# A change to a kernel

A Trainium2 kernel in raw Bass. Each change is traced through the code before it is run; then its result is given, and at the end why.

## The inputs

The reference program's inputs, by name, type and shape:

~~~text
x: float32 [4096, 128]
adj: float32 [4096, 4096]
L0_gnn_W: float32 [128, 256]
L0_gnn_b: float32 [128]
L1_gnn_W: float32 [128, 128]
L1_gnn_b: float32 [128]
L2_gnn_W_msg: float32 [128, 128]
L2_gnn_b_msg: float32 [128]
L2_gnn_W_ih: float32 [384, 128]
L2_gnn_W_hh: float32 [384, 128]
L2_gnn_b_ih: float32 [384]
L2_gnn_b_hh: float32 [384]
L3_gnn_W1: float32 [128, 128]
L3_gnn_b1: float32 [128]
L3_gnn_W2: float32 [128, 128]
L3_gnn_b2: float32 [128]
~~~

## The kernel

This version passes the check below. Parts that the changes do not touch are left out, as marked.

~~~python
import concourse.bass as bass
from concourse import mybir
from contextlib import ExitStack
P = 128
N = 4096
BLK = 512
TPB = BLK // P
NB = N // BLK
NT = N // P
LAYERS = 5
SLOTS = 4
UNITS = 2 * NB
UK = TPB // 2
STAGED = 4
TOPK = 4
GSLOTS = 4
(IDENT, W_SELF, W_NEIGH, W_L1, W_MSG, W_IR, W_IZ, W_IN, W_HR, W_HZ, W_HN, W_LAP1, W_LAP2,
 ROW_L1, ROW_LAP1, ROW_LAP2) = range(16)
(C_L0, C_MSG, C_IR, C_IZ, C_IN, C_HR, C_HZ, C_HN) = range(8)
PACK = 16 * P + 8
class Steps:
    def __init__(self, eng, sem):
        self.eng, self.sem, self.base, self.n = eng, sem, 0, 0
    def add(self, ins):
        ins.then_inc(self.sem, 1)
        self.n += 1
    def value(self):
        return self.base + self.n
    def settle(self):
        self.eng.wait_ge(self.sem, self.value())
    def turn(self, base):
        self.base, self.n = base, 0
def loaded_value(q, m):
    return 16 * (NB // SLOTS * q + m // SLOTS + 1)
def gnn_stack(nc, x_in, at_in, pack_in, scaled_rows, out):
    fp32, bf16, u32 = mybir.dt.float32, mybir.dt.bfloat16, mybir.dt.uint32
    ALU, ACT = mybir.AluOpType, mybir.ActivationFunctionType
    ctx = ExitStack()
    with ctx:
        def sb(name, shape, dt=fp32):
            return ctx.enter_context(nc.sbuf_tensor(name, shape, dt))
        def sem(name):
            return ctx.enter_context(nc.semaphore(name))
        r32 = mybir.dt.float32r
        place = [(nc.sbuf_base + 31) // 32 * 32]
        def at(name, shape, dt, offset):
            return nc.alloc_sbuf_tensor_at(name, shape, dt, offset=offset)
        def take(name, kib):
            place[0] += kib * 1024
            ctx.enter_context(nc.sbuf_tensor(name, [P, kib * 256], fp32))
            return place[0] - kib * 1024
        even, odd_at = take("area_even", 32), take("area_odd", 32)
        G_hi = [at("G_even_hi", [P, NB, TPB, P], r32, even), at("G_odd_hi", [P, NB, TPB, P], r32, odd_at)]
        G_lo = [at("G_even_lo", [P, NB, TPB, P], r32, even + 16384),
                at("G_odd_lo", [P, NB, TPB, P], r32, odd_at + 16384)]
        G_first = at("G_first", [P, NB, TPB, P], fp32, even)
        scores = [at(f"scores{n}", [P, N], fp32, even + 16384 * n) for n in range(2)]
        near = at("near", [P, NB, TPB, P], fp32, even)
        landing = at("landing", [P, GSLOTS, TOPK, P], fp32, even + 16384)
        X = sb("X", [P, NB, TPB, P])
        G_last = sb("G_last", [P, NB, TPB, P])
        HT = sb("HT", [P, NB, BLK])
        ring = sb("ring", [P, SLOTS, TPB, BLK])
        A_hi = sb("A_hi", [P, STAGED, UK, BLK], r32)
        A_lo = sb("A_lo", [P, STAGED, UK, BLK], r32)
        pack = sb("pack", [P, PACK])
        colsum = sb("colsum", [P, TPB, BLK])
        gate_z = colsum[:, 2, :]
        cand = colsum[:, 3, :]
        rows_T = sb("rows_T", [P, BLK])
        gate_z = colsum[:, 2, :]
        cand = colsum[:, 3, :]
        nat = sb("nat", [P, TPB, P])
        hn = sb("hn", [P, TPB, P])
        gate_r = hn[:, :, :].rearrange("p t f -> p (t f)")
        hTs = sb("hTs", [P, BLK])
        stats = sb("stats", [P, TPB, 6])
        meanvar = sb("meanvar", [P, TPB, 2])
# ... lines 79 to 86 left out
        neg_sq = sb("neg_sq", [P, NT])
        sq_aug = colsum[0:3, :, :].bitcast(bf16).rearrange("p t (b n) -> p (t b) n", n=BLK)
        part_hi = sb("part_hi", [3, BLK], bf16)
        part_mid = sb("part_mid", [3, BLK], bf16)
# ... lines 91 to 105 left out
        ps = ctx.enter_context(nc.psum_tensor("ps", [P, 8, BLK], fp32))
        TB, GB, AUX = 2, 3, 4
        w = lambda i: pack[:, i * P:(i + 1) * P]
        col = lambda i: pack[:, 16 * P + i:16 * P + i + 1]
        ident = w(IDENT)
        flat = lambda t, b: t[:, b, :, :].rearrange("p t f -> p (t f)")
        pack_loaded, consts_set = sem("pack_loaded"), sem("consts_set")
        x_loaded = [sem(f"x_loaded{b}") for b in range(NB)]
        at_loaded = [sem(f"at_loaded{s}") for s in range(SLOTS)]
        used, summed = sem("used"), sem("summed")
        upper_ready, lower_ready = sem("upper_ready"), sem("lower_ready")
        unit_used = sem("unit_used")
        rowsT_ready, nat_full = sem("rowsT_ready"), sem("nat_full")
        stats_ready, std_ready, hn_ready = sem("stats_ready"), sem("std_ready"), sem("hn_ready")
        hT_full, hTs_ready, g_full, g_ready = sem("hT_full"), sem("hTs_ready"), sem("g_full"), sem("g_ready")
        ghi_ready = sem("ghi_ready")
        raw_full, raw_ready = sem("raw_full"), sem("raw_ready")
        colsum_ready, degree_full = sem("colsum_ready"), sem("degree_full")
        pair_ready, root_ready, inv_ready = sem("pair_ready"), sem("root_ready"), sem("inv_ready")
        v_ready, ss_ready, ssmax_ready, norm_ready = sem("v_ready"), sem("ss_ready"), sem("ssmax_ready"), sem("norm_ready")
        gates_full, rz_ready, t_ready, n_ready, u_ready = (
            sem("gates_full"), sem("rz_ready"), sem("t_ready"), sem("n_ready"), sem("u_ready"))
        z_ready, zT_full, z2_ready, sqrow_full, aug_ready = (
            sem("z_ready"), sem("zT_full"), sem("z2_ready"), sem("sqrow_full"), sem("aug_ready"))
        ztile_ready, half_full, half_out, scanned = sem("ztile_ready"), sem("half_full"), sem("half_out"), sem("scanned")
        negsq_ready = sem("negsq_ready")
        clamp_ready, dist_ready, simil_ready, deg2_ready, root2_ready = (
            sem("clamp_ready"), sem("dist_ready"), sem("simil_ready"), sem("deg2_ready"), sem("root2_ready"))
        last_ready, lasthi_ready, lastlo_ready = sem("last_ready"), sem("lasthi_ready"), sem("lastlo_ready")
        rows_stored = sem("rows_stored")
        gathered = [sem(f"gathered{s}") for s in range(GSLOTS)]
        picks_ready = sem("picks_ready")
        weighted, x_final, out_stored = sem("weighted"), sem("x_final"), sem("out_stored")
        bias_ready, dve_step, act_step = sem("bias_ready"), sem("dve_step"), sem("act_step")
        SPARES = 8
        spare = sb("spare", [P, 3 * SPARES])
        holds = [0]
        def hold(eng, semaphore, value):
            eng.wait_ge(semaphore, value)
            if isinstance(value, int):
                return
            holds[0] += 1
            at = lambda e: spare[:, e * SPARES + holds[0] % SPARES:e * SPARES + holds[0] % SPARES + 1]
            if eng is nc.vector:
                nc.vector.memset(at(0), 0.0)
            elif eng is nc.scalar:
                nc.scalar.activation(at(1), ones[:, :], ACT.Copy)
            else:
                nc.gpsimd.tensor_tensor(at(2), ones[:, :], ones[:, :], ALU.add)
        block = ctx.enter_context(nc.Block())
        @block.sync
        def _(sp):
            sp.dma_start(pack[:, :], pack_in).then_inc(pack_loaded, 16)
            for b in range(NB):
                sp.dma_start(X[:, b, :, :], x_in[:, b, :, :]).then_inc(x_loaded[b], 16)
            def load_block(q, summing, splitting):
                for m in range(NB):
                    last = NB * q + m - SLOTS
                    if not isinstance(q, int) or last >= 0:
                        if summing or (m < SLOTS and not splitting):
                            sp.wait_ge(used, last + 1)
                            sp.wait_ge(summed, last + 1)
                        else:
                            sp.wait_ge(lower_ready, 2 * (last + 1 - NB * NB))
                    sp.dma_start(ring[:, m % SLOTS, :, :], at_in[q % NB, m, :, :, :])\
                        .then_inc(at_loaded[m % SLOTS], 16)
            load_block(0, True, False)
            with sp.Fori(1, NB) as q:
                load_block(q, True, False)
            load_block(NB, False, False)
            with sp.Fori(NB + 1, LAYERS * NB) as q:
                load_block(q, False, True)
        @block.tensor
        def _(pe):
            mm = nc.tensor.matmul
            def first_block(b, after):
                acc = ps[:, b % 2, :]
                if isinstance(b, int):
                    pe.wait_ge(hTs_ready, 1)
                else:
                    pe.wait_ge(rowsT_ready, b - 1)
                mm(acc, w(W_SELF), HT[:, b, :], start=True, stop=False)
                for m in range(NB):
                    if isinstance(b, int):
                        pe.wait_ge(g_ready, m + 1)
                    pe.wait_ge(at_loaded[m % SLOTS], loaded_value(b, m))
                    for k in range(TPB):
                        last = mm(acc, G_first[:, m, k, :], ring[:, m % SLOTS, k, :],
                                  start=False, stop=(m == NB - 1 and k == TPB - 1))
                    last.then_inc(used, 1)
                    if m in after:
                        after[m]()
            def split_block(p, b, after):
                q = NB * p + b
                odd = 1 if p == 4 else p % 2
                acc = ps[:, b % 2, :]
                pe.wait_ge(rowsT_ready, q - 1)
                for u in range(UNITS):
                    m = u // 2
                    if isinstance(b, int) and u % 2 == 0:
                        if p < 4:
                            pe.wait_ge(g_ready, NB * p + m + 1)
                        else:
                            pe.wait_ge(lastlo_ready, m + 1)
                    pe.wait_ge(lower_ready, UNITS * (q - NB) + u + 1)
                    for k in range(UK):
                        kk = u % 2 * UK + k
                        hi, lo = A_hi[:, u % STAGED, k, :], A_lo[:, u % STAGED, k, :]
                        mm(acc, G_hi[odd][:, m, kk, :], hi, start=(u == 0 and k == 0), stop=False)
                        mm(acc, G_hi[odd][:, m, kk, :], lo, start=False, stop=False)
                        last = mm(acc, G_lo[odd][:, m, kk, :], hi, start=False,
                                  stop=(u == UNITS - 1 and k == UK - 1))
                    last.then_inc(unit_used, 1)
                    if u in after:
                        after[u]()
            def to_natural(p, b):
                q = NB * p + b
                if p == 2:
                    pe.wait_ge(u_ready, b + 1)
                    src = cand
                else:
                    pe.wait_ge(rowsT_ready, q + 1)
                    src = rows_T
                if p == 3 and not (isinstance(b, int) and b == 0):
                    pe.wait_ge(z2_ready, b)
                elif p == 4:
                    if not (isinstance(b, int) and b == 0):
                        pe.wait_ge(x_final, b)
                else:
                    pe.wait_ge(hTs_ready, q + NB)
                for n in range(TPB):
                    last = nc.tensor.transpose(ps[:, TB, n * P:(n + 1) * P], src[:, n * P:(n + 1) * P], ident)
                last.then_inc(nat_full, 1)
            def h_transposes(h):
                pe.wait_ge(hn_ready, h + 1)
                if not (isinstance(h, int) and h == 0):
                    pe.wait_ge(hTs_ready, h)
                for n in range(TPB):
                    last = nc.tensor.transpose(ps[:, TB, n * P:(n + 1) * P], hn[:, n, :], ident)
                last.then_inc(hT_full, 1)
            def operand(h, weight, raw=None):
                pe.wait_ge(hTs_ready, h + 1)
                if not (isinstance(h, int) and h == 0):
                    pe.wait_ge(g_ready, h)
                for n in range(TPB):
                    last = mm(ps[:, GB, n * P:(n + 1) * P], hTs[:, n * P:(n + 1) * P], w(weight),
# ... lines 252 to 258 left out
            def degree_sums(b):
                pe.wait_ge(colsum_ready, b + 1)
                if not (isinstance(b, int) and b == 0):
                    pe.wait_ge(pair_ready, b)
                for n in range(TPB):
                    last = mm(ps[:, AUX, n:n + 1], colsum[:, 0, n * P:(n + 1) * P], ones[:, :],
                              start=True, stop=True)
                last.then_inc(degree_full, 1)
            def gates(b):
                pe.wait_ge(rowsT_ready, 2 * NB + b + 1)
                if isinstance(b, int) and b == 0:
                    pe.wait_ge(pair_ready, NB)
                else:
                    pe.wait_ge(raw_ready, b)
                for n, (wi, wh) in enumerate(((W_IR, W_HR), (W_IZ, W_HZ))):
                    mm(ps[:, AUX + n, :], w(wi), rows_T[:, :], start=True, stop=False)
                    mm(ps[:, AUX + n, :], w(wh), HT[:, b, :], start=False, stop=True)
                mm(ps[:, AUX + 2, :], w(W_IN), rows_T[:, :], start=True, stop=True)
                mm(ps[:, AUX + 3, :], w(W_HN), HT[:, b, :], start=True, stop=True).then_inc(gates_full, 1)
            def z_transposes(b):
                pe.wait_ge(z_ready, b + 1)
                for n in range(TPB):
                    last = nc.tensor.transpose(ps[:, TB, n * P:(n + 1) * P], nat[:, n, :], ident)
                last.then_inc(zT_full, 1)
            def square_row(b):
                pe.wait_ge(z2_ready, b + 1)
                if isinstance(b, int) and b == 0:
                    pe.wait_ge(g_ready, 4 * NB)
                else:
                    pe.wait_ge(aug_ready, b)
                mm(ps[0:3, GB, :], halves[:, :], hTs[:, :], start=True, stop=True).then_inc(sqrow_full, 1)
            def steps(p, b):
                h = NB * (p + 1) + b
                natural = lambda: to_natural(p, b)
                layernormed = lambda: h_transposes(h)
                return ((lambda: (degree_sums(b), natural()), layernormed, lambda: operand(h, W_L1)),
                        (natural, layernormed, lambda: operand(h, W_MSG)),
                        (lambda: gates(b), natural, layernormed, lambda: operand(h, W_LAP1, W_LAP2)),
                        (natural, lambda: z_transposes(b), lambda: square_row(b)),
                        (natural,))[p]
            def over(at_units, p, b):
                return dict(zip(at_units, steps(p, b)))
            pe.wait_ge(pack_loaded, 16)
# ... lines 302 to 314 left out
            pe.wait_ge(aug_ready, NB)
            def pair_rows(t, odd):
                pe.wait_ge(ztile_ready, t + 1)
                zt = (gate_r, hTs)[odd][:, 0:P]
                for half in range(2):
                    if not (isinstance(t, int) and t == 0):
                        pe.wait_ge(half_out, 2 * t + half - 1)
                    for c in range(4 * half, 4 * half + 4):
                        mm(ps[:, c, :], zt, HT[:, c, :], start=True, stop=False)
                        last = mm(ps[:, c, :], ones3[:, :], sq_aug[:, c, :], start=False, stop=True)
                    last.then_inc(half_full, 1)
            pair_rows(0, 0)
# ... lines 327 to 333 left out
            with pe.Fori(1, NB) as b:
                split_block(4, b, over(PE_AT[4], 4, b - 1))
            for step in steps(4, NB - 1):
                step()
        @block.scalar
        def _(act):
            def f(out_ap, in_ap, func, **k):
                return nc.scalar.activation(out_ap, in_ap, func, **k)
            def copy_out(p, b):
                q = NB * p + b
                if p == 0:
                    act.wait_ge(used, NB * (b + 1))
                else:
                    act.wait_ge(unit_used, UNITS * (q - NB + 1))
                if p or not isinstance(b, int):
                    act.wait_ge(nat_full, q)
                if p == 0:
                    ins = f(rows_T[:, :], ps[:, b % 2, :], ACT.Relu, bias=col(C_L0))
                elif p == 2:
                    ins = f(rows_T[:, :], ps[:, b % 2, :], ACT.Relu, bias=col(C_MSG))
                else:
                    ins = f(rows_T[:, :], ps[:, b % 2, :], ACT.Copy)
                ins.then_inc(rowsT_ready, 1)
            def roots(h):
                act.wait_ge(stats_ready, h + 1)
                f(std[:, :], meanvar[:, :, 1], ACT.Sqrt, bias=eps_ln[:, :]).then_inc(std_ready, 1)
            def rectify(h, b, p):
                act.wait_ge(hT_full, h + 1)
                if p in (0, 2):
                    f(HT[:, b, :], ps[:, TB, :], ACT.Relu)
                f(hTs[:, :], ps[:, TB, :], ACT.Relu).then_inc(hTs_ready, 1)
            def operand_out(h, b, p):
                act.wait_ge(g_full, h + 1)
                if p == 0:
                    f(flat(G_first, b), ps[:, GB, :], ACT.Copy).then_inc(g_ready, 1)
                    return
                if p == 2:
# ... lines 371 to 377 left out
                if p == 3:
                    act.wait_ge(raw_full, b + 1)
                    f(flat(G_last, b), ps[:, AUX, :], ACT.Copy).then_inc(raw_ready, 1)
            def degree_roots(b):
                act.wait_ge(pair_ready, b + 1)
                f(deg_root[:, :, :], deg_pair[:, :, :], ACT.Sqrt).then_inc(root_ready, 1)
            def squares(p, b):
                act.wait_ge(v_ready if p == 1 else z_ready, b + 1)
                for n in range(TPB):
                    last = f(gate_r[:, n * P:(n + 1) * P], nat[:, n, :], ACT.Square,
                             accum_out=ssum[:, n:n + 1] if p == 1 else neg_sq[:, bass.ds(b * TPB + n, 1)])
                if p == 1:
                    last.then_inc(ss_ready, 1)
            def norms(b):
                act.wait_ge(ssmax_ready, b + 1)
                f(norm[:, :], ssum[:, :], ACT.Sqrt).then_inc(norm_ready, 1)
            def sigmoids(b):
                act.wait_ge(gates_full, b + 1)
                act.wait_ge(bias_ready, 1)
                f(gate_r[:, :], ps[:, AUX, :], ACT.Sigmoid, bias=gate_bias[:, 0:1])
                f(gate_z, ps[:, AUX + 1, :], ACT.Sigmoid, bias=gate_bias[:, 1:2]).then_inc(rz_ready, 1)
            def candidate(b):
                act.wait_ge(t_ready, b + 1)
                f(hTs[:, :], cand, ACT.Tanh, bias=col(C_IN)).then_inc(n_ready, 1)
            def z_out(b):
                act.wait_ge(zT_full, b + 1)
                f(HT[:, b, :], ps[:, TB, :], ACT.Copy)
                f(hTs[:, :], ps[:, TB, :], ACT.Square).then_inc(z2_ready, 1)
            def send(b):
                act.wait_ge(x_final, b + 1)
                act.dma_start(out[b, :, :, :], X[:, b, :, :]).then_inc(out_stored, 16)
            def steps(p, b):
                h = NB * (p + 1) + b
                tail = (lambda: roots(h), lambda: rectify(h, b, p + 1), lambda: operand_out(h, b, p + 1))
                out_of = lambda: copy_out(p, b)
                return ((out_of, lambda: degree_roots(b), *tail),
                        (out_of, lambda: squares(1, b), lambda: norms(b), *tail),
                        (out_of, lambda: sigmoids(b), lambda: candidate(b), *tail),
                        (out_of, lambda: squares(3, b), lambda: z_out(b)),
                        (out_of, lambda: send(b)))[p]
            def over(at_units, p, b):
                return dict(zip(at_units, steps(p, b)))
            def upper_block(q, after):
                for u in range(UNITS):
                    m, n = u // 2, UNITS * (q - NB) + u
                    if u % 2 == 0:
                        act.wait_ge(at_loaded[m % SLOTS], loaded_value(q, m))
                    if not isinstance(q, int) or n >= STAGED:
                        act.wait_ge(unit_used, n - STAGED + 1)
                    f(A_hi[:, u % STAGED, :, :], ring[:, m % SLOTS, u % 2 * UK:u % 2 * UK + UK, :],
                      ACT.Copy).then_inc(upper_ready, 1)
                    if u in after:
                        after[u]()
            act.wait_ge(pack_loaded, 16)
            act.wait_ge(consts_set, 1)
            for b in range(NB):
                roots(b)
                rectify(b, b, 0)
                operand_out(b, b, 0)
            for step in steps(0, 0):
# ... lines 438 to 441 left out
            for p in range(1, 4):
                upper_block(NB * p, over(ACT_AT[p - 1], p - 1, NB - 1))
                with act.Fori(1, NB) as b:
                    upper_block(NB * p + b, over(ACT_AT[p], p, b - 1))
            for step in steps(3, NB - 1):
                step()
            act.wait_ge(negsq_ready, 1)
            act.wait_ge(aug_ready, NB)
            def stage_tile(t, odd):
                if isinstance(t, int) and t < 2:
                    act.wait_ge(z2_ready, NB)
                else:
                    act.wait_ge(half_full, 2 * t - 2)
                f((gate_r, hTs)[odd][:, 0:P], HT[:, :, :].rearrange("p b (t n) -> p (b t) n", n=P)[:, t, :],
                  ACT.Copy).then_inc(ztile_ready, 1)
            def pair_out(t, odd):
                if not (isinstance(t, int) and t < 2):
                    act.wait_ge(scanned, t - 1)
                for half in range(2):
                    hold(act, half_full, 2 * t + half + 1)
                    f(scores[odd][:, half * (N // 2):(half + 1) * (N // 2)],
                      ps[:, 4 * half:4 * half + 4, :].rearrange("p c n -> p (c n)"), ACT.Identity,
                      scale=2.0, bias=neg_sq[:, bass.ds(t, 1)]).then_inc(half_out, 1)
            stage_tile(0, 0)
            stage_tile(1, 1)
            def two_tiles(t):
                for odd in range(2):
                    pair_out(t + odd, odd)
                    stage_tile(t + odd + 2, odd)
# ... lines 471 to 481 left out
            for b in range(NB):
                act.wait_ge(last_ready, b + 1)
                f(flat(G_hi[1], b), flat(G_last, b), ACT.Copy).then_inc(lasthi_ready, 1)
            upper_block(4 * NB, {})
            with act.Fori(1, NB) as b:
# ... lines 487 to 491 left out
        def _(dve):
            v = nc.vector
            own = Steps(dve, dve_step)
            def rows_of(t, b):
                return flat(t, b)
            def statistics(h, b):
                for n in range(TPB):
                    last = v.bn_stats(stats[:, n, :], X[:, b, n, :])
                own.add(last)
                hold(dve, dve_step, own.value())
                for n in range(TPB):
                    last = v.bn_aggr(meanvar[:, n, :], stats[:, n, :])
                last.then_inc(stats_ready, 1)
            def normalise(h, b):
                dve.wait_ge(std_ready, h + 1)
                own.add(v.reciprocal(rstd[:, :], std[:, :]))
                own.settle()
                if not (isinstance(h, int) and h == 0):
                    dve.wait_ge(hT_full, h)
                for n in range(TPB):
                    last = v.tensor_scalar(hn[:, n, :], X[:, b, n, :], meanvar[:, n, 0:1], rstd[:, n:n + 1],
                                           ALU.subtract, ALU.mult)
                last.then_inc(hn_ready, 1)
            def operand_rest(b, p):
                odd = p % 2
                dve.wait_ge(ghi_ready, NB * (p - 1) + b + 1)
                if p == 2:
                    last = v.tensor_tensor(flat(G_lo[odd], b), ps[:, GB, :], flat(G_hi[odd], b).bitcast(fp32),
                                           ALU.subtract)
                else:
                    for n in range(TPB):
                        last = v.scalar_tensor_tensor(
                            G_lo[odd][:, b, n, :], ps[:, GB, n * P:(n + 1) * P],
                            inv_root[:, b, 1 if p == 1 else 0, n:n + 1],
                            G_hi[odd][:, b, n, :].bitcast(fp32), ALU.mult, ALU.subtract)
                last.then_inc(g_ready, 1)
            def sum_pieces(b, after):
                if not (isinstance(b, int) and b == 0):
                    dve.wait_ge(degree_full, b)
                for m in range(NB):
                    dve.wait_ge(at_loaded[m % SLOTS], loaded_value(b, m))
                    if m == 0:
                        ins = v.tensor_copy(colsum[:, :, :], ring[:, m % SLOTS, :, :])
                    else:
                        dve.wait_ge(summed, NB * b + m)
                        ins = v.tensor_tensor(colsum[:, :, :], colsum[:, :, :], ring[:, m % SLOTS, :, :],
                                              ALU.add)
                    ins.then_inc(summed, 1)
                    if m in after:
                        after[m]()
                dve.wait_ge(summed, NB * (b + 1))
                own.add(v.tensor_tensor(colsum[:, 0:2, :], colsum[:, 0:2, :], colsum[:, 2:4, :], ALU.add))
                own.settle()
                v.tensor_tensor(colsum[:, 0, :], colsum[:, 0, :], colsum[:, 1, :],
                                ALU.add).then_inc(colsum_ready, 1)
            def degrees(b):
                dve.wait_ge(degree_full, b + 1)
                if not (isinstance(b, int) and b == 0):
                    dve.wait_ge(root_ready, b)
                v.tensor_copy(degree[:, b, :], ps[:, AUX, 0:TPB])
                v.tensor_copy(deg_pair[:, 0, :], ps[:, AUX, 0:TPB])
                v.tensor_scalar(deg_pair[:, 1, :], ps[:, AUX, 0:TPB], 1.0, None, ALU.add).then_inc(pair_ready, 1)
            def inverse_roots(b):
                dve.wait_ge(root_ready, b + 1)
                v.reciprocal(inv_root[:, b, :, :], deg_root[:, :, :]).then_inc(inv_ready, 1)
            def add_rows(p, b):
                dve.wait_ge(nat_full, NB * p + b + 1)
                own.add(v.tensor_tensor(rows_of(X, b), rows_of(X, b), ps[:, TB, :], ALU.add))
                hold(dve, dve_step, own.value())
            def l1_rows(b):
                q = NB + b
                dve.wait_ge(nat_full, q + 1)
                sums = nat[:, :, :].rearrange("p t f -> p (t f)")
                own.add(v.tensor_tensor(sums, rows_of(G_lo[1], b).bitcast(fp32), ps[:, TB, :], ALU.add))
                own.settle()
                own.add(v.tensor_tensor(sums, sums, rows_of(G_hi[1], b).bitcast(fp32), ALU.add))
                own.settle()
                for n in range(TPB):
                    last = v.scalar_tensor_tensor(nat[:, n, :], nat[:, n, :], inv_root[:, b, 1, n:n + 1],
                                                  w(ROW_L1), ALU.mult, ALU.add)
                last.then_inc(v_ready, 1)
            def square_floor(b):
                dve.wait_ge(ss_ready, b + 1)
                v.tensor_scalar(ssum[:, :], ssum[:, :], 1e-24, None, ALU.max).then_inc(ssmax_ready, 1)
            def add_unit_rows(b):
                dve.wait_ge(norm_ready, b + 1)
                own.add(v.reciprocal(rstd[:, :], norm[:, :]))
                own.settle()
                for n in range(TPB):
                    last = v.scalar_tensor_tensor(X[:, b, n, :], nat[:, n, :], rstd[:, n:n + 1], X[:, b, n, :],
                                                  ALU.mult, ALU.add)
                own.add(last)
                hold(dve, dve_step, own.value())
            def reset(b):
                dve.wait_ge(rz_ready, b + 1)
                own.add(v.scalar_tensor_tensor(cand, ps[:, AUX + 3, :], col(C_HN), gate_r[:, :],
                                               ALU.add, ALU.mult))
                own.settle()
                v.tensor_tensor(cand, cand, ps[:, AUX + 2, :], ALU.add).then_inc(t_ready, 1)
            def update(b):
                dve.wait_ge(n_ready, b + 1)
                own.add(v.tensor_tensor(cand, HT[:, b, :], hTs[:, :], ALU.subtract))
                own.settle()
                own.add(v.tensor_tensor(cand, cand, gate_z, ALU.mult))
                own.settle()
                v.tensor_tensor(cand, cand, hTs[:, :], ALU.add).then_inc(u_ready, 1)
            def lap_rows(b):
                dve.wait_ge(nat_full, 3 * NB + b + 1)
                for n in range(TPB):
                    last = v.scalar_tensor_tensor(nat[:, n, :], ps[:, TB, n * P:(n + 1) * P],
                                                  inv_root[:, b, 0, n:n + 1], w(ROW_LAP1), ALU.mult, ALU.add)
                own.add(last)
                own.settle()
                z = nat[:, :, :].rearrange("p t f -> p (t f)")
                v.scalar_tensor_tensor(z, z, 0.1, z, ALU.mult, ALU.max).then_inc(z_ready, 1)
# ... lines 607 to 623 left out
            def steps(p, b):
                h = NB * (p + 1) + b
                tail = (lambda: normalise(h, b), lambda: operand_rest(b, p + 1))
                return ((lambda: degrees(b), lambda: (inverse_roots(b), add_rows(0, b), statistics(h, b)), *tail),
                        (lambda: l1_rows(b), lambda: square_floor(b),
                         lambda: (add_unit_rows(b), statistics(h, b)), *tail),
                        (lambda: reset(b), lambda: update(b),
                         lambda: (add_rows(2, b), statistics(h, b)), *tail),
                        (lambda: lap_rows(b), lambda: square_parts(b)),
                        (lambda: weigh(b, 0), lambda: weigh(b, 1), lambda: weigh(b, 2), lambda: weigh(b, 3),
                         lambda: last_rows(b)))[p]
            def over(at_units, p, b):
                return dict(zip(at_units, steps(p, b)))
            def lower_block(q, after):
                for u in range(UNITS):
                    m, n = u // 2, UNITS * (q - NB) + u
                    dve.wait_ge(upper_ready, n + 1)
                    v.tensor_tensor(A_lo[:, u % STAGED, :, :], ring[:, m % SLOTS, u % 2 * UK:u % 2 * UK + UK, :],
                                    A_hi[:, u % STAGED, :, :].bitcast(fp32), ALU.subtract).then_inc(lower_ready, 1)
                    if u in after:
                        after[u]()
            def counted(loop, bodies, expected):
                start = own.value()
                with loop as b:
                    own.turn(start + (b - 1) * expected)
                    bodies(b)
                    assert own.n == expected, own.n
                return start
            dve.wait_ge(pack_loaded, 16)
            v.tensor_tensor(gate_bias[:, :], pack[:, 16 * P + C_IR:16 * P + C_IR + 2],
                            pack[:, 16 * P + C_HR:16 * P + C_HR + 2], ALU.add).then_inc(bias_ready, 1)
            for b in range(NB):
                dve.wait_ge(x_loaded[b], 16)
                statistics(b, b)
                normalise(b, b)
            sum_pieces(0, {})
            start = counted(dve.Fori(1, NB), lambda b: sum_pieces(b, over(DVE_FIRST, 0, b - 1)), DVE_STEPS[0])
            own.turn(start + (NB - 1) * DVE_STEPS[0])
            for p in range(1, 4):
                lower_block(NB * p, over(DVE_AT[p - 1], p - 1, NB - 1))
                start = counted(dve.Fori(1, NB),
                                lambda b: lower_block(NB * p + b, over(DVE_AT[p], p, b - 1)), DVE_STEPS[p])
                own.turn(start + (NB - 1) * DVE_STEPS[p])
            for step in steps(3, NB - 1):
                step()
            dve.wait_ge(z2_ready, NB)
            v.tensor_scalar(neg_sq[:, :], neg_sq[:, :], -1.0, None, ALU.mult).then_inc(negsq_ready, 1)
            def scan(t, odd):
                dve.wait_ge(half_out, 2 * t + 2)
                row = scores[odd][:, :]
                own.add(v.max(best[:, t, :], row))
                own.settle()
                v.max_index(best_at[:, t, :], best[:, t, :], row).then_inc(scanned, 1)
            for t in range(NT):
                scan(t, t % 2)
            dve.wait_ge(scanned, NT)
            v.tensor_scalar(simil[:, :, :], best[:, :, 0:TOPK], 0.0, None, ALU.min).then_inc(clamp_ready, 1)
            dve.wait_ge(simil_ready, 1)
            own.add(v.reduce_sum(deg2[:, :], simil[:, :, :], axis=mybir.AxisListType.X))
# ... lines 683 to 693 left out
            for b in range(NB):
                dve.wait_ge(lasthi_ready, b + 1)
                v.tensor_tensor(flat(G_lo[1], b), flat(G_last, b), flat(G_hi[1], b).bitcast(fp32),
                                ALU.subtract).then_inc(lastlo_ready, 1)
            def weigh(b, k):
                dve.wait_ge(gathered[k], 16 * TOPK * (b + 1))
                slot, dst, t = landing[:, k, :, :], near[:, b, k, :], b * TPB + k
                own.add(v.tensor_scalar(dst, slot[:, 0, :], simil[:, t, 0:1], None, ALU.mult))
                for r in range(1, TOPK):
                    own.settle()
                    ins = v.scalar_tensor_tensor(dst, slot[:, r, :], simil[:, t, r:r + 1], dst,
                                                 ALU.mult, ALU.add)
                    if r < TOPK - 1:
                        own.add(ins)
                ins.then_inc(weighted, 1)
            def last_rows(b):
                dve.wait_ge(weighted, TPB * b + TPB)
# ... lines 711 to 729 left out
        def _(pool):
            g = nc.gpsimd
            g.memset(ones3[:, :], 1.0)
            g.memset(halves[:, :], -0.5)
            g.memset(ones[:, :], 1.0)
            g.memset(eps_ln[:, :], 1e-5)
            g.memset(eps_d2[:, :], 1e-10).then_inc(consts_set, 1)
            pool.wait_ge(last_ready, NB)
            pool.dma_start(scaled_rows.rearrange("(b t p) f -> p (b t) f", t=TPB, p=P),
                           G_last.rearrange("p b t f -> p (b t) f")).then_inc(rows_stored, 16)
            pool.wait_ge(rows_stored, 16)
            def gather(t, k):
                if not (isinstance(t, int) and t < GSLOTS):
                    pool.wait_ge(weighted, t - GSLOTS + 1)
                g.tensor_copy(picks[:, k, :], best_at[:, t, 0:TOPK]).then_inc(picks_ready, 1)
                hold(pool, picks_ready, t + 1)
                for r in range(TOPK):
                    pool.indirect_dma_start(
                        out=landing[:, k, r, :], out_offset=None, in_=scaled_rows,
                        in_offset=bass.IndirectOffsetOnAxis(ap=picks[:, k, r:r + 1], axis=0),
                    ).then_inc(gathered[k], 16)
            for k in range(GSLOTS):
                gather(k, k)
            with pool.Fori(1, NT // GSLOTS) as turn:
                for k in range(GSLOTS):
                    gather(GSLOTS * turn + k, k)
PE_FIRST, DVE_FIRST = (0, 3, 5), (0, 1, 2, 5)
PE_AT = {0: (1, 9, 13), 1: (1, 11, 13), 2: (1, 7, 12, 13), 3: (1, 6, 10), 4: (1,)}
ACT_AT = {0: (0, 3, 8, 11, 15), 1: (0, 6, 8, 10, 14, 15), 2: (0, 4, 7, 11, 14, 15), 3: (0, 6, 10), 4: (0, 9)}
DVE_AT = {0: (1, 5, 9, 15), 1: (5, 7, 9, 11, 15), 2: (5, 8, 10, 12, 15), 3: (5, 13), 4: (0, 1, 2, 3, 6)}
DVE_STEPS = (4, 6, 6, 7, 14)
def kernel(**inputs):
    import numpy as np
    import concourse.bacc as bacc
    from concourse.bass_utils import run_bass_kernel_spmd
    fp32 = mybir.dt.float32
    get = lambda n: np.asarray(inputs[n])
    x = np.ascontiguousarray(get("x").reshape(NB, TPB, P, P).transpose(2, 0, 1, 3))
    at = np.ascontiguousarray(get("adj").reshape(NB, BLK, NB, TPB, P).transpose(0, 2, 4, 3, 1))
    w0, w1, wm = get("L0_gnn_W"), get("L1_gnn_W"), get("L2_gnn_W_msg")
    wi, wh = get("L2_gnn_W_ih"), get("L2_gnn_W_hh")
    bi, bh = get("L2_gnn_b_ih").reshape(3, P), get("L2_gnn_b_hh").reshape(3, P)
    mats = [np.eye(P, dtype=np.float32), w0[:, :P].T, w0[:, P:].T, w1.T, wm.T]
    mats += [wi[g * P:(g + 1) * P].T for g in range(3)] + [wh[g * P:(g + 1) * P].T for g in range(3)]
    mats += [get("L3_gnn_W1"), get("L3_gnn_W2")]
    mats += [np.broadcast_to(get(n), (P, P)) for n in ("L1_gnn_b", "L3_gnn_b1", "L3_gnn_b2")]
    cols = [get("L0_gnn_b"), get("L2_gnn_b_msg"), bi[0], bi[1], bi[2], bh[0], bh[1], bh[2]]
    pack = np.ascontiguousarray(np.concatenate(mats + [c.reshape(P, 1) for c in cols], axis=1))
    nc = bacc.Bacc("TRN2", target_bir_lowering=False, num_devices=1, dynamic_dma_scratch_size=8192)
    arrays = {"x_rows": x, "adj_t": at, "packed": pack}
    aps = [nc.dram_tensor(n, a.shape, fp32, kind="ExternalInput").ap() for n, a in arrays.items()]
    scaled_rows = nc.dram_tensor("scaled_rows", (N, P), fp32, kind="Internal").ap()
    out = nc.dram_tensor("out_rows", (NB, P, TPB, P), fp32, kind="ExternalOutput").ap()
    gnn_stack(nc, *aps, scaled_rows, out)
    r = run_bass_kernel_spmd(nc, [arrays], core_ids=[0])
    got = r.results[0]["out_rows"]
    return np.ascontiguousarray(got.transpose(0, 2, 1, 3)).reshape(N, P)
~~~

## The check

Each version is built for the chip and then run in the instruction-level simulator with its race detector on. The run must end, and the outputs must be finite and agree with the reference within bounds. A version can fail by a data race, a semaphore race, a deadlock, NaN or inf, wrong values, a read of memory that it has not written, or a refusal by the build. The simulator fills memory that was never written with NaN and refuses most reads of bytes that still belong to an earlier tile. The race detector takes semaphore waits and drains, with what follows from them, as order. Queue order serves between TensorE's matmuls and transposes, except in the row-tile case below; on another engine it does not order a compute instruction's write after an earlier compute instruction's read, whatever the distance. It also counts as data races, when nothing orders them, two engines on one PSUM bank and 32-partition quadrant, reads included; two matmuls from different row tiles of one tiling mode into one bank and quadrant; and two Pool instructions in which different Q7 cores both read or both write the same 16 partitions, the cores being counted from each operand's start partition. A wait on an engine's compute instruction covers its earlier compute instructions. Most reads of SBUF or PSUM bytes last written under another tensor's name are refused, padding included.

## Change 1, to the kernel above

~~~diff
--- before.py
+++ after.py
@@ -8,9 +8,9 @@
 NB = N // BLK
 NT = N // P
 LAYERS = 5
-SLOTS = 4
-UNITS = 2 * NB
-UK = TPB // 2
+UK = 2
+UNITS = N // P // UK
+SLOTS = 8
 STAGED = 4
 TOPK = 4
 GSLOTS = 4
@@ -30,8 +30,15 @@
         self.eng.wait_ge(self.sem, self.value())
     def turn(self, base):
         self.base, self.n = base, 0
-def loaded_value(q, m):
-    return 16 * (NB // SLOTS * q + m // SLOTS + 1)
+def loaded_value(q, u):
+    return 16 * (UNITS // SLOTS * q + u // SLOTS + 1)
+def whole(u):
+    return u % 4 == 3
+def rank(u):
+    return u - (u + 1) // 4
+SPLITS = rank(UNITS)
+def split_count(q, u):
+    return SPLITS * (q - NB) + rank(u) + 1
 def gnn_stack(nc, x_in, at_in, pack_in, scaled_rows, out):
     fp32, bf16, u32 = mybir.dt.float32, mybir.dt.bfloat16, mybir.dt.uint32
     ALU, ACT = mybir.AluOpType, mybir.ActivationFunctionType
@@ -60,9 +67,10 @@
         X = sb("X", [P, NB, TPB, P])
         G_last = sb("G_last", [P, NB, TPB, P])
         HT = sb("HT", [P, NB, BLK])
-        ring = sb("ring", [P, SLOTS, TPB, BLK])
+        ring = sb("ring", [P, SLOTS, UK, BLK])
         A_hi = sb("A_hi", [P, STAGED, UK, BLK], r32)
         A_lo = sb("A_lo", [P, STAGED, UK, BLK], r32)
+        G_whole = sb("G_whole", [P, UNITS // 4, UK, P])
         pack = sb("pack", [P, PACK])
         colsum = sb("colsum", [P, TPB, BLK])
         gate_z = colsum[:, 2, :]
@@ -114,7 +122,7 @@
         at_loaded = [sem(f"at_loaded{s}") for s in range(SLOTS)]
         used, summed = sem("used"), sem("summed")
         upper_ready, lower_ready = sem("upper_ready"), sem("lower_ready")
-        unit_used = sem("unit_used")
+        whole_ready = sem("whole_ready")
         rowsT_ready, nat_full = sem("rowsT_ready"), sem("nat_full")
         stats_ready, std_ready, hn_ready = sem("stats_ready"), sem("std_ready"), sem("hn_ready")
         hT_full, hTs_ready, g_full, g_ready = sem("hT_full"), sem("hTs_ready"), sem("g_full"), sem("g_ready")
@@ -158,23 +166,33 @@
             sp.dma_start(pack[:, :], pack_in).then_inc(pack_loaded, 16)
             for b in range(NB):
                 sp.dma_start(X[:, b, :, :], x_in[:, b, :, :]).then_inc(x_loaded[b], 16)
-            def load_block(q, summing, splitting):
-                for m in range(NB):
-                    last = NB * q + m - SLOTS
+            def load_block(q):
+                for u in range(UNITS):
+                    last = UNITS * q + u - SLOTS
+                    owner, lu = (q, u - SLOTS) if u >= SLOTS else (q - 1, u + UNITS - SLOTS)
+                    first = isinstance(q, int) and last < UNITS * NB
                     if not isinstance(q, int) or last >= 0:
-                        if summing or (m < SLOTS and not splitting):
+                        if first or whole(lu):
                             sp.wait_ge(used, last + 1)
+                        if first:
                             sp.wait_ge(summed, last + 1)
-                        else:
-                            sp.wait_ge(lower_ready, 2 * (last + 1 - NB * NB))
-                    sp.dma_start(ring[:, m % SLOTS, :, :], at_in[q % NB, m, :, :, :])\
-                        .then_inc(at_loaded[m % SLOTS], 16)
-            load_block(0, True, False)
+                        elif not whole(lu):
+                            sp.wait_ge(lower_ready, split_count(owner, lu))
+                    sp.dma_start(ring[:, u % SLOTS, :, :], at_in[q % NB, u, :, :, :])\
+                        .then_inc(at_loaded[u % SLOTS], 16)
+            def load_first(q):
+                for u in range(UNITS):
+                    last = UNITS * q + u - SLOTS
+                    sp.wait_ge(used, last + 1)
+                    sp.wait_ge(summed, last + 1)
+                    sp.dma_start(ring[:, u % SLOTS, :, :], at_in[q, u, :, :, :])\
+                        .then_inc(at_loaded[u % SLOTS], 16)
+            load_block(0)
             with sp.Fori(1, NB) as q:
-                load_block(q, True, False)
-            load_block(NB, False, False)
+                load_first(q)
+            load_block(NB)
             with sp.Fori(NB + 1, LAYERS * NB) as q:
-                load_block(q, False, True)
+                load_block(q)
         @block.tensor
         def _(pe):
             mm = nc.tensor.matmul
@@ -185,16 +203,16 @@
                 else:
                     pe.wait_ge(rowsT_ready, b - 1)
                 mm(acc, w(W_SELF), HT[:, b, :], start=True, stop=False)
-                for m in range(NB):
-                    if isinstance(b, int):
-                        pe.wait_ge(g_ready, m + 1)
-                    pe.wait_ge(at_loaded[m % SLOTS], loaded_value(b, m))
-                    for k in range(TPB):
-                        last = mm(acc, G_first[:, m, k, :], ring[:, m % SLOTS, k, :],
-                                  start=False, stop=(m == NB - 1 and k == TPB - 1))
+                for u in range(UNITS):
+                    if isinstance(b, int) and u % 2 == 0:
+                        pe.wait_ge(g_ready, u // 2 + 1)
+                    pe.wait_ge(at_loaded[u % SLOTS], loaded_value(b, u))
+                    for k in range(UK):
+                        last = mm(acc, G_first[:, u // 2, u % 2 * UK + k, :], ring[:, u % SLOTS, k, :],
+                                  start=False, stop=(u == UNITS - 1 and k == UK - 1))
                     last.then_inc(used, 1)
-                    if m in after:
-                        after[m]()
+                    if u in after:
+                        after[u]()
             def split_block(p, b, after):
                 q = NB * p + b
                 odd = 1 if p == 4 else p % 2
@@ -202,20 +220,29 @@
                 pe.wait_ge(rowsT_ready, q - 1)
                 for u in range(UNITS):
                     m = u // 2
-                    if isinstance(b, int) and u % 2 == 0:
-                        if p < 4:
+                    if isinstance(b, int):
+                        if p == 4:
+                            pe.wait_ge(lastlo_ready, m + 1)
+                        elif whole(u):
+                            pe.wait_ge(whole_ready, (p - 1) * (UNITS // 4) + u // 4 + 1)
+                        else:
                             pe.wait_ge(g_ready, NB * p + m + 1)
-                        else:
-                            pe.wait_ge(lastlo_ready, m + 1)
-                    pe.wait_ge(lower_ready, UNITS * (q - NB) + u + 1)
+                    if whole(u):
+                        pe.wait_ge(at_loaded[u % SLOTS], loaded_value(q, u))
+                    else:
+                        pe.wait_ge(lower_ready, split_count(q, u))
                     for k in range(UK):
                         kk = u % 2 * UK + k
-                        hi, lo = A_hi[:, u % STAGED, k, :], A_lo[:, u % STAGED, k, :]
-                        mm(acc, G_hi[odd][:, m, kk, :], hi, start=(u == 0 and k == 0), stop=False)
-                        mm(acc, G_hi[odd][:, m, kk, :], lo, start=False, stop=False)
-                        last = mm(acc, G_lo[odd][:, m, kk, :], hi, start=False,
-                                  stop=(u == UNITS - 1 and k == UK - 1))
-                    last.then_inc(unit_used, 1)
+                        end = u == UNITS - 1 and k == UK - 1
+                        if whole(u):
+                            G = G_last[:, m, kk, :] if p == 4 else G_whole[:, u // 4, k, :]
+                            last = mm(acc, G, ring[:, u % SLOTS, k, :], start=False, stop=end)
+                        else:
+                            hi, lo = A_hi[:, rank(u) % STAGED, k, :], A_lo[:, rank(u) % STAGED, k, :]
+                            mm(acc, G_hi[odd][:, m, kk, :], hi, start=(u == 0 and k == 0), stop=False)
+                            mm(acc, G_hi[odd][:, m, kk, :], lo, start=False, stop=False)
+                            last = mm(acc, G_lo[odd][:, m, kk, :], hi, start=False, stop=end)
+                    last.then_inc(used, 1)
                     if u in after:
                         after[u]()
             def to_natural(p, b):
@@ -341,10 +368,7 @@
                 return nc.scalar.activation(out_ap, in_ap, func, **k)
             def copy_out(p, b):
                 q = NB * p + b
-                if p == 0:
-                    act.wait_ge(used, NB * (b + 1))
-                else:
-                    act.wait_ge(unit_used, UNITS * (q - NB + 1))
+                act.wait_ge(used, UNITS * (q + 1))
                 if p or not isinstance(b, int):
                     act.wait_ge(nat_full, q)
                 if p == 0:
@@ -419,13 +443,12 @@
                 return dict(zip(at_units, steps(p, b)))
             def upper_block(q, after):
                 for u in range(UNITS):
-                    m, n = u // 2, UNITS * (q - NB) + u
-                    if u % 2 == 0:
-                        act.wait_ge(at_loaded[m % SLOTS], loaded_value(q, m))
-                    if not isinstance(q, int) or n >= STAGED:
-                        act.wait_ge(unit_used, n - STAGED + 1)
-                    f(A_hi[:, u % STAGED, :, :], ring[:, m % SLOTS, u % 2 * UK:u % 2 * UK + UK, :],
-                      ACT.Copy).then_inc(upper_ready, 1)
+                    if not whole(u):
+                        act.wait_ge(at_loaded[u % SLOTS], loaded_value(q, u))
+                        if not isinstance(q, int) or q > NB or rank(u) >= STAGED:
+                            act.wait_ge(used, UNITS * q + u - STAGED * 4 // 3)
+                        f(A_hi[:, rank(u) % STAGED, :, :], ring[:, u % SLOTS, :, :],
+                          ACT.Copy).then_inc(upper_ready, 1)
                     if u in after:
                         after[u]()
             act.wait_ge(pack_loaded, 16)
@@ -528,18 +551,18 @@
             def sum_pieces(b, after):
                 if not (isinstance(b, int) and b == 0):
                     dve.wait_ge(degree_full, b)
-                for m in range(NB):
-                    dve.wait_ge(at_loaded[m % SLOTS], loaded_value(b, m))
-                    if m == 0:
-                        ins = v.tensor_copy(colsum[:, :, :], ring[:, m % SLOTS, :, :])
+                for u in range(UNITS):
+                    dve.wait_ge(at_loaded[u % SLOTS], loaded_value(b, u))
+                    half = colsum[:, u % 2 * UK:u % 2 * UK + UK, :]
+                    if u < 2:
+                        ins = v.tensor_copy(half, ring[:, u % SLOTS, :, :])
                     else:
-                        dve.wait_ge(summed, NB * b + m)
-                        ins = v.tensor_tensor(colsum[:, :, :], colsum[:, :, :], ring[:, m % SLOTS, :, :],
-                                              ALU.add)
+                        dve.wait_ge(summed, UNITS * b + u - 1)
+                        ins = v.tensor_tensor(half, half, ring[:, u % SLOTS, :, :], ALU.add)
                     ins.then_inc(summed, 1)
-                    if m in after:
-                        after[m]()
-                dve.wait_ge(summed, NB * (b + 1))
+                    if u in after:
+                        after[u]()
+                dve.wait_ge(summed, UNITS * (b + 1))
                 own.add(v.tensor_tensor(colsum[:, 0:2, :], colsum[:, 0:2, :], colsum[:, 2:4, :], ALU.add))
                 own.settle()
                 v.tensor_tensor(colsum[:, 0, :], colsum[:, 0, :], colsum[:, 1, :],
@@ -636,12 +659,25 @@
                 return dict(zip(at_units, steps(p, b)))
             def lower_block(q, after):
                 for u in range(UNITS):
-                    m, n = u // 2, UNITS * (q - NB) + u
-                    dve.wait_ge(upper_ready, n + 1)
-                    v.tensor_tensor(A_lo[:, u % STAGED, :, :], ring[:, m % SLOTS, u % 2 * UK:u % 2 * UK + UK, :],
-                                    A_hi[:, u % STAGED, :, :].bitcast(fp32), ALU.subtract).then_inc(lower_ready, 1)
+                    if not whole(u):
+                        dve.wait_ge(upper_ready, split_count(q, u))
+                        v.tensor_tensor(A_lo[:, rank(u) % STAGED, :, :], ring[:, u % SLOTS, :, :],
+                                        A_hi[:, rank(u) % STAGED, :, :].bitcast(fp32),
+                                        ALU.subtract).then_inc(lower_ready, 1)
                     if u in after:
                         after[u]()
+            def whole_rows(p, j):
+                m, kk = (4 * j + 3) // 2, (4 * j + 3) % 2 * UK
+                dve.wait_ge(used, UNITS * NB * p)
+                dve.wait_ge(g_ready, NB * p + m + 1)
+                v.tensor_tensor(G_whole[:, j, :, :], G_hi[p % 2][:, m, kk:kk + UK, :].bitcast(fp32),
+                                G_lo[p % 2][:, m, kk:kk + UK, :].bitcast(fp32), ALU.add).then_inc(whole_ready, 1)
+            def with_whole_rows(p, after):
+                both = dict(after)
+                for j, u in enumerate((2, 5, 9, 15)):
+                    first = after.get(u, lambda: None)
+                    both[u] = lambda j=j, first=first: (first(), whole_rows(p, j))
+                return both
             def counted(loop, bodies, expected):
                 start = own.value()
                 with loop as b:
@@ -660,7 +696,7 @@
             start = counted(dve.Fori(1, NB), lambda b: sum_pieces(b, over(DVE_FIRST, 0, b - 1)), DVE_STEPS[0])
             own.turn(start + (NB - 1) * DVE_STEPS[0])
             for p in range(1, 4):
-                lower_block(NB * p, over(DVE_AT[p - 1], p - 1, NB - 1))
+                lower_block(NB * p, with_whole_rows(p, over(DVE_AT[p - 1], p - 1, NB - 1)))
                 start = counted(dve.Fori(1, NB),
                                 lambda b: lower_block(NB * p + b, over(DVE_AT[p], p, b - 1)), DVE_STEPS[p])
                 own.turn(start + (NB - 1) * DVE_STEPS[p])
@@ -753,9 +789,9 @@
             with pool.Fori(1, NT // GSLOTS) as turn:
                 for k in range(GSLOTS):
                     gather(GSLOTS * turn + k, k)
-PE_FIRST, DVE_FIRST = (0, 3, 5), (0, 1, 2, 5)
+PE_FIRST, DVE_FIRST = (1, 7, 11), (1, 3, 5, 11)
 PE_AT = {0: (1, 9, 13), 1: (1, 11, 13), 2: (1, 7, 12, 13), 3: (1, 6, 10), 4: (1,)}
-ACT_AT = {0: (0, 3, 8, 11, 15), 1: (0, 6, 8, 10, 14, 15), 2: (0, 4, 7, 11, 14, 15), 3: (0, 6, 10), 4: (0, 9)}
+ACT_AT = {0: (0, 3, 8, 11, 14), 1: (0, 6, 8, 10, 13, 14), 2: (0, 4, 7, 11, 13, 14), 3: (0, 6, 10), 4: (0, 9)}
 DVE_AT = {0: (1, 5, 9, 15), 1: (5, 7, 9, 11, 15), 2: (5, 8, 10, 12, 15), 3: (5, 13), 4: (0, 1, 2, 3, 6)}
 DVE_STEPS = (4, 6, 6, 7, 14)
 def kernel(**inputs):
@@ -765,7 +801,7 @@
     fp32 = mybir.dt.float32
     get = lambda n: np.asarray(inputs[n])
     x = np.ascontiguousarray(get("x").reshape(NB, TPB, P, P).transpose(2, 0, 1, 3))
-    at = np.ascontiguousarray(get("adj").reshape(NB, BLK, NB, TPB, P).transpose(0, 2, 4, 3, 1))
+    at = np.ascontiguousarray(get("adj").reshape(NB, BLK, UNITS, UK, P).transpose(0, 2, 4, 3, 1))
     w0, w1, wm = get("L0_gnn_W"), get("L1_gnn_W"), get("L2_gnn_W_msg")
     wi, wh = get("L2_gnn_W_ih"), get("L2_gnn_W_hh")
     bi, bh = get("L2_gnn_b_ih").reshape(3, P), get("L2_gnn_b_hh").reshape(3, P)
~~~

### Trace

1. Hunks in order.
- Constants: `UK = 2`, `UNITS = 16`, `SLOTS = 8`.
- Helpers: `whole(u)` marks units 3, 7, 11, 15; `rank`, `SPLITS`, `split_count`; `loaded_value` counts units.
- Buffers: `ring` becomes [P, 8, 2, 512]; `G_whole` [P, 4, 2, 128] is new.
- Semaphores: `unit_used` goes, `whole_ready` comes, and `used` now counts units in every phase.
- SP: loads per unit, with `used`, `summed` or `lower_ready` freeing a slot.
- PE: `first_block` per unit; `split_block` multiplies whole units directly from `ring` and the others from `A_hi`/`A_lo`.
- ACT: `copy_out` waits on `used`; `upper_block` skips whole units and takes a new wait for `A_hi` reuse.
- DVE: `sum_pieces` per half; `lower_block` skips whole units; `whole_rows` fills `G_whole`.
- Placement tables and the host layout of `at` change.

2. Space. `ring` was 4*4*512*4 = 32 KiB and is 8*2*512*4 = 32 KiB. `G_whole` adds 4*2*128*4 = 4 KiB per partition. Some allocations are left out, so the total cannot be formed; the growth is small.

3. Numbering. `rank` gives 0,1,2 for units 0,1,2; 3,4,5 for 4,5,6; 6,7,8 for 8,9,10; 9,10,11 for 12,13,14. `SPLITS = rank(16)` = 12, a multiple of `STAGED`, so `rank(u) % STAGED` is continuous across blocks. `split_count(8, 0)` = 1 and `split_count(9, 0)` = 13, matching 12 increments a block.

4. Is a ring slot refilled too early? In block 8, units 0 to 7 have `last` 120 to 127, so `first` holds and both `used` and `summed` are awaited. Unit 8 follows unit 0 through `lower_ready` 1. Unit 11 follows whole unit 3 through `used` >= 132, which is unit 3 of block 8. For q = 9, u = 7, `owner` is 8 and `lu` is 15, giving `used` >= 144. For q = 39, u = 15, `lu` is 7 and `last + 1` is 632 = 16*39 + 8. The lower read follows the upper read by `dve.wait_ge(upper_ready, split_count(q, u))`, so `lower_ready` frees the slot from both engines. Each slot has its own semaphore, and two loads per block agree with `16 * (2 * q + u // 8 + 1)`. The slots hold.

5. First phase sums. Unit u adds into its half after `summed` >= 16b + u - 1, which covers unit u - 2, the previous writer of that half. The closing fold waits for 16(b + 1). At the next block unit 0 writes after `degree_full`, unit 1 writes columns whose read was settled. Order is complete here.

6. `G_whole`. `whole_rows(p, 0)` runs after unit 2, waits `g_ready` for m = 1, and increments `whole_ready`; PE unit 3 waits for (p - 1)*4 + 1. For j = 3 it runs after `operand_rest` at unit 15, so `g_ready` 8p + 8 has its producer earlier on DVE. Overwriting in phase 2 waits `used` >= 256, the end of phase 1. In phase 4 `G_last` is read after `lastlo_ready`, whose producer reads final `G_last` itself. Both stationary sources are written first.

7. `A_hi` reuse: does `act.wait_ge(used, UNITS * q + u - STAGED * 4 // 3)` cover the last PE reader? `STAGED * 4 // 3` is 16 // 3 = 5. Rank r replaces rank r - 4, held by unit v, and PE raises `used` to 16q + v + 1 when it has read v.
- u = 0: previous reader is rank 8 of the former block, unit 10; needed 16(q - 1) + 11 = 16q - 5; awaited 16q - 5. Covered.
- u = 1: rank 9, unit 12; needed 16q - 3; awaited 16q - 4. One short.
- u = 2: rank 10, unit 13; needed 16q - 2; awaited 16q - 3. One short.
- u = 4: rank 11, unit 14; needed 16q - 1; awaited 16q - 1. Covered.
- u = 5: rank 0, unit 0; needed 16q + 1; awaited 16q. One short.
- u = 6: unit 1; needed 16q + 2; awaited 16q + 1. One short.
- u = 8: unit 2; needed and awaited 16q + 3. Covered.
- u = 9: rank 3, unit 4; needed 16q + 5; awaited 16q + 4. One short.
Four ranks span six units only in some places and five in the others.

8. Do other ACT waits make up the missing count? For u = 1 and 2, `ACT_AT[p][0]` = 0 puts `copy_out` of the former block after unit 0, and it waits `used` >= 16q. Those two close.
In block 8, units 5 and 6 follow `degree_roots` at unit 3. That waits `pair_ready`, which follows `degree_full`, which PE issues after unit 1; PE completes matmuls in program order, as the Trainium skill's TensorE page states. These close too.

9. Block 8, u = 9. ACT writes `A_hi[:, 3]` (rank 7) after `used` >= 132, so units 0 to 3 are done. PE unit 4 reads `A_hi[:, 3, k, :]` as `hi`. The other ACT wait nearby is `roots` at unit 8, on `stats_ready`; its statistics follow `nat_full` from PE after unit 1. The load of unit 9 waits on `lower_ready` for unit 1, which says nothing of PE unit 4. `whole_rows` waits `used` >= 128 and a `g_ready` count, and neither covers PE unit 4. Nothing orders the read with the write.

10. Block 9 and the phase 1 loop: at u = 5 the wait is `used` >= 144, the end of block 8, and `ACT_AT[1]` has only `copy_out` before it (next entry 6). PE unit 0 of block 9 may still be reading `A_hi[:, 0]` when rank 4 is written there. Loading unit 5 waits for unit 13 of the former block, so that adds no order. The same gap returns in every block of that loop. `A_lo` inherits it: `lower_block` waits only on `upper_ready` and on nothing from PE.

11. Does a hang come before it? PE unit 3 needs `whole_rows(p, 0)`, placed after DVE unit 2, which needs upper unit 2. In phase 2, PE's `natural` after unit 7 waits DVE `update` after unit 8; upper unit 8 needs `used` 16q + 3 at most, already raised. PE's transposes after unit 12 wait DVE `normalise` after unit 12, whose upper runs before ACT's `rectify` at 13. No cycle appears. The ACT tables were moved to 13 and 14, still after their producers. The left-out `operand` and `operand_out` lines cannot order PE's unit 4 of block 8 ahead of ACT's unit 9, since those steps run at PE unit 13 and ACT unit 14.

12. Weighing. Space and deadlock look sound. The shortfall of one in the reuse wait leaves ACT writes and PE reads of one `A_hi` slot unordered, first in block 8 at unit 9 and then in each later block. It depends on no unusual schedule for the detector, which judges by waits. The values may well come out right, but a data race is the forecast.

Verdict before the run: it fails with a data race (chance of passing: 4 in 100).

### Result

The version failed with a data race.

~~~text
RaceCondition: Single-core race (core 0)
WRITE(A_hi) without proper synchronization with prior op READ(A_hi) which is PE instruction #471, but this WRITE is only synchronized with PE instructions through #468.
Prior Instruction I-750 :  PE Matmult out=[dt.float32@ps_set:[[4096, 128], [1, 512]]] in=[dt.float32r@A_hi_set+3072:[[4096, 128], [1, 512]], dt.float32r@G_odd_lo_52_set+1024:[[4096, 128], [1, 128]]] start_tensor_calc=False stop_tensor_calc=False tile_size=(128, 128) tile_position=(0, 0) 
Current Instruction I-2234 : ACT Activation wait:S[used]>=132 out=[dt.float32r@A_hi_set+3072:[[4096, 128], [1, 1024]]] in=[dt.float32@ring_set+1024:[[8192, 128], [1, 1024]], 0, 1, 0] func=ActivationFunctionType.Copy  update:S[upper_ready]++1
~~~

## Trying a fix

Step 9 found it: `wait:S[used]>=132` belongs to ACT's write for unit 9, while PE unit 4 reads `A_hi_set+3072` and needs 133. Units 10, 13 and 14 are also one short. The repair must wait four units back, five only where `u % 4 == 0`.

~~~diff
--- before.py
+++ after.py
@@ -447,5 +447,5 @@
                         act.wait_ge(at_loaded[u % SLOTS], loaded_value(q, u))
                         if not isinstance(q, int) or q > NB or rank(u) >= STAGED:
-                            act.wait_ge(used, UNITS * q + u - STAGED * 4 // 3)
+                            act.wait_ge(used, UNITS * q + u - (STAGED + 1 if u % 4 == 0 else STAGED))
                         f(A_hi[:, rank(u) % STAGED, :, :], ring[:, u % SLOTS, :, :],
                           ACT.Copy).then_inc(upper_ready, 1)
~~~

The awaited counts become exactly those of the last PE reader for all twelve split units, across block ends too. `A_lo` inherits the order through `upper_ready`. The stricter waits could close a cycle: units 13 and 14 now need PE units 8 and 9, whose placed steps depend on ACT and DVE work at earlier units, so none is seen. Space is unchanged. A later fault in the left-out lines or in phases 2 to 4 could still be hidden. Chance of passing: 85 in 100.

The patched version passed the check.

The run confirms the patched wait and shows no second fault; it tests no position alone, and the patched version was not run on a chip. The patch cures the fault: each split unit awaits exactly its slot's last reader, and no legitimate overlap or part of the change is given up. The forecast's "whose placed steps depend" is false: `PE_AT` places none at unit 8, and unit 9's step follows its increment of `used`.

## Why change 1 failed

The rule is the check's own: another engine's write may follow a read only when waits or drains, directly or through what follows from them, cover that read. The Trainium skill's architecture page gives the reason: engines run independently, and unsynchronised access to one memory is a real hazard.

Before the change no unit skipped the staging ring, so `n - STAGED + 1` on `unit_used` was exact. A chip could overwrite a slot PE is still reading.

The trace in hindsight. The forecast was right. Step 7 decided it by setting needed against awaited counts, and step 9 reached the exact pair of unit 9 and PE unit 4. Both hold.

Recounted, the constant 5 is also short at units 10, 13 and 14, which step 7's list stops before. Step 8's closures hold through `copy_out` and `pair_ready`.

Step 10's second gap, block 9 unit 5 with 144 awaited and 145 needed, is absent from the patched version, which awaits 145; so is the `A_lo` gap. The pass also settles the space and deadlock doubts of steps 2 and 11 for this version. Step 6's claim about final `G_last` rests partly on the left-out writer behind `last_ready`.

To carry over. When a change makes some units skip a staging ring but still counts all units on the release semaphore, recompute the awaited value for every position from the slot's true last reader; a constant offset fitted to the longest reuse window (six units here) is too early in the shorter ones (five), and a race follows wherever no other wait makes up the difference.
